# A change to a kernel

A Trainium2 kernel in raw Bass. Each change is traced through the code before it is run; then its result is given, and at the end why.

## The inputs

The reference program's inputs, by name, type and shape:

~~~text
x: float32 [1, 2048, 256]
ctx_1024: float32 [1, 1601, 256]
g_xattn: float32 [1]
g_ffn: float32 [1]
L0_xattn_Wq: float32 [16, 256, 64]
L0_xattn_Wk: float32 [16, 256, 64]
L0_xattn_Wv: float32 [16, 256, 64]
L0_xattn_Wo: float32 [1024, 256]
L0_ffn_w_gate: float32 [768, 256]
L0_ffn_w_up: float32 [768, 256]
L0_ffn_w_down: float32 [256, 768]
~~~

## The kernel

This version passes the check below. Parts that the changes do not touch are left out, as marked.

~~~python
import concourse.bass as bass
from concourse import mybir
from contextlib import ExitStack
import numpy as np
F32 = mybir.dt.float32
F32R = mybir.dt.float32r
I16 = mybir.dt.int16
I32 = mybir.dt.int32
ALU = mybir.AluOpType
ACT = mybir.ActivationFunctionType
AX = mybir.AxisListType
S = 2048
T = 1601
M = 256
H = 16
D = 64
F = 768
BLOCK = 32
P = 128
KT = M // P
FT = F // P
PAIRS = H // 2
CHUNK = 512
CHUNKS = S // CHUNK
TOK = S // P
TT = -(-T // P)
TLAST = T - (TT - 1) * P
TE = T + 1
STEPS = CHUNKS * TT
HALF = 400
MPIECES = [(0, HALF), (HALF, HALF), (2 * HALF, HALF + 2), (TE - HALF - 2, HALF + 2)]
UNITS = (TOK // CHUNKS) * len(MPIECES)
RING = 4
SCALE = float(D) ** -0.5
EPS = 1e-5
ROUND = 1.5 * 2.0 ** 23
QMAX = 2.0 ** 15 - 1
WMAX = 2.0 ** 3 - 1
TINY = 1e-12
SIG = 65536.0
N_TURNED = 24
ACT_TURNED = [0, 2, 4, 6, 8]
DVE_TURNED = [n for n in range(N_TURNED) if n not in ACT_TURNED]
N_WT = 8
N_DN = 3
W_STEPS = 12
WEIGHTS_AT = [i for i in range(1, STEPS) if i % TT not in (2, 9)][:2 * W_STEPS]
TURNED_AT = [38, 39, 40, 47, 48, 49, 50, 51]
LAYERNORM_AT = [36, 37, 40, 44, 48, 50]
ACT_ROUNDS = [0, 1, 3, 4]
X, GATE, UP, GS, OUT = range(5)
OUT3 = ["D3'", "Oa3'", "Ob3'"]
PREP = [f"{k}{n}" for k in "KQV" for n in range(4)]
BEFORE_M = ["K0", "K1", "K2", "K3", "Q0"]
WITHIN_M = {2: "Q1", 6: "V0", 10: "V1", 14: "V2"}
PROLOGUE = BEFORE_M + [WITHIN_M[n] for n in sorted(WITHIN_M)] + ["T0"]
D_AT, OA_AT, OB_AT, T_AT, PREP_AT = 2, 6, 7, 10, (0, 9, 12)
FULL = {}
for _c in range(CHUNKS):
    _d = "3'" if _c == 0 else str(_c - 1)
    FULL.update({TT * _c + _i: _n for _i, _n in (
        (D_AT, "D" + _d), (OA_AT, "Oa" + _d), (OB_AT, "Ob" + _d), (T_AT, f"T{(_c + 1) % CHUNKS}"),
        *((PREP_AT[_k], (["V3+"] + PREP)[3 * _c + _k]) for _k in range(3)))})
FIRST = {i: n for i, n in FULL.items() if n != "Ob3'"}
FIRST.update({D_AT: "Q2+", OA_AT: "Q3+"})
LAST = {i: n for i, n in FULL.items() if n not in PREP + ["T0"]}
LAST.update({i: f"W{n}" for n, i in enumerate(TURNED_AT)})
assert len(LAST) == 4 * CHUNKS + N_WT
TWO_UNITS = [2, 2, 2, 3, 3, 2, 3, 3, 2, 3, 2, 2, 3]
EARLY = sum(TWO_UNITS[-2:])
def desk_order(first=False, last=False):
    return FIRST if first else LAST if last else FULL
def desk_before(p, name):
    def at(order):
        return [order[i] for i in sorted(order)].index(name)
    if isinstance(p, int) and p == -1:
        return PROLOGUE.index(name)
    if isinstance(p, int) and p == 0:
        return len(PROLOGUE) + at(FIRST)
    ahead = len(PROLOGUE) + len(FIRST) - len(FULL)
    if isinstance(p, int) and p == PAIRS:
        return ahead + len(FULL) * (PAIRS - 1) + len(LAST) + OUT3.index(name)
    return p * len(FULL) + (ahead + at(LAST if isinstance(p, int) and p == PAIRS - 1 else FULL))
def prepared(p, name, b):
    return (p, 1 - b) if name.endswith("+") else (p + 1, b)
def units_of_two(d, last=False):
    cycle, n = d // TT, d % TT
    at = EARLY + sum(TWO_UNITS[:n])
    out = [(2 * cycle + 1 + u // UNITS, u % UNITS) for u in range(at, at + TWO_UNITS[n])]
    return [(c, u) for c, u in out if not (last and c >= CHUNKS)]
def quarters_at(d, first=False):
    return [(c, q) for c in range(1 if first else 0, CHUNKS) for q in range(4)
            if (TT * c + D_AT + 1) // 2 + q // 2 == d]
assert sum(TWO_UNITS) == 2 * UNITS
def gated_block(nc, x, ctx, g_xattn, g_ffn, wq, wk, wv, wo, w_gate, w_up, w_down, out):
    whole = ExitStack()
    with whole:
        def sem(name):
            return whole.enter_context(nc.semaphore(name))
        def keep(name, shape, dt=F32):
            return whole.enter_context(nc.sbuf_tensor(name, shape, dt))
        xacc = keep("xacc", [P, TOK, M])
        ident = keep("ident", [P, P])
        ones = keep("ones", [P, D])
        gates = keep("gates", [P, 2])
        tg = keep("tg", [P, 2])
        st = keep("st", [P, TOK, 6])
        mv = keep("mv", [P, TOK, 2])
        sd = keep("sd", [P, TOK])
        rs = keep("rs", [P, TOK])
        epst = keep("epst", [P, 1])
        ones1 = keep("ones1", [1, P])
        hi_x = keep("hi_x", [P, TOK])
        lo_x = keep("lo_x", [P, TOK])
        rsi = keep("rsi", [P, TOK])
        tgs = keep("tgs", [P, 1])
        lanes = keep("lanes", [P, 5, 6])
        part = keep("part", [P, 5])
        big = keep("big", [1, 5])
        unit = keep("unit", [1, 5])
        raw = keep("raw", [1, 5])
        inv = keep("inv", [1, 5])
        sc1 = keep("sc1", [1, 5, 2])
        scb = keep("scb", [P, 5, 2])
        ring = keep("ring", [P, RING, 2 * CHUNK])
        xn = ring[:, :, :].rearrange("p r (a m) -> p (r a) m", m=M)
        att = ExitStack()
        def sb(name, shape, dt=F32):
            return att.enter_context(nc.sbuf_tensor(name, shape, dt))
        def pair_buffers(b):
            q_hi.append(sb(f"q_hi{b}", [P, S], F32R))
            q_lo.append(sb(f"q_lo{b}", [P, S], F32R))
            k_hi.append(sb(f"k_hi{b}", [P, TE], F32R))
            k_lo.append(sb(f"k_lo{b}", [P, TE], F32R))
            v_pair.append(sb(f"v_pair{b}", [P, TT, P]))
        q_hi, q_lo, k_hi, k_lo, v_pair = [], [], [], [], []
        pair_buffers(0)
        xnT = sb("xnT", [P, KT, S])
        ctxT = sb("ctxT", [P, KT, TE])
        pair_buffers(1)
        ctx_nat = [v_pair[b][:, :, :] for b in range(2)]
        psum_p = sb("psum_p", [P, 2, 2 * CHUNK])
        o_sb = sb("o_sb", [P, 2, CHUNK])
        shift = sb("shift", [P, 2, CHUNK], F32R)
        shift_one = sb("shift_one", [P, P], F32R)
        w_qkv = [sb(f"w_{n}", [P, KT, P]) for n in "qkv"]
        w_o = sb("w_o", [P, M])
        mx = sb("mx", [P, 2, TOK // CHUNKS, len(MPIECES)])
        nm = sb("nm", [P, 2 * TOK // CHUNKS])
        nmT = sb("nmT", [2 * TOK // CHUNKS, P], F32R)
        att.close()
        ffn = ExitStack()
        def sf(name, shape, dt=F32):
            return ffn.enter_context(nc.sbuf_tensor(name, shape, dt))
        def one_after_the_other(first, *then):
            with ExitStack() as scope:
                buffer = scope.enter_context(nc.sbuf_tensor(*first))
            others = [sf(*t) for t in then]
            size = [sum(4 // (2 if dt == I16 else 1) * int(np.prod(shape[1:])) for _, shape, dt in ts)
                    for ts in ((first,), then)]
            if size[0] > size[1]:
                sf(first[0] + "_rest", [P, (size[0] - size[1]) // 4])
            return buffer, others
        w_nat, (xq_lo,) = one_after_the_other(("w_nat", [P, 2 * FT, M], F32), ("xq_lo", [P, KT, S], F32R))
        wmax = sf("wmax", [P, 3 * FT * M // BLOCK])
        wsc = sf("wsc", [P, 3 * FT * M // BLOCK])
        winv = sf("winv", [P, 3 * FT * M // BLOCK])
        w_hl, ints = one_after_the_other(("w_hl", [P, 2, 2, KT, F], F32R),
                                         *((f"ints{n}", [P, S], I16) for n in range(4)))
        w_hi, w_lo = w_hl[:, :, 0], w_hl[:, :, 1]
        w_dn = sf("w_dn", [P, FT, M])
        gate = sf("gate", [P, FT, S])
        up = sf("up", [P, FT, S])
        wd_nat = sf("wd_nat", [P, FT, M])
        xq_hi = sf("xq_hi", [P, KT, S], F32R)
        ffn.close()
        xn2 = up[:, FT - 2:, :].rearrange("p a s -> p (a s)").rearrange("p (j m) -> p j m", m=M)
        int_a, int_b = ([ints[2 * m + b][:, :] for b in range(2)] for m in range(2))
        sig = [ring[:, 2 * b:2 * b + 2, :].rearrange("p r n -> p (r n)") for b in range(2)]
        int_s = [s_.bitcast(I32) for s_ in sig]
        sc = [whole.enter_context(nc.psum_tensor(f"scores{b}", [P, 2 * CHUNK], F32)) for b in range(2)]
        mb = whole.enter_context(nc.psum_tensor("mb", [P, 2 * CHUNK], F32))
        ob = whole.enter_context(nc.psum_tensor("ob", [P, CHUNK], F32))
        desk = whole.enter_context(nc.psum_tensor("desk", [P, CHUNK], F32))
        quad = [sc[n // 2][:, (n % 2) * CHUNK:(n % 2 + 1) * CHUNK] for n in range(4)]
        mpair = [t[:, :].rearrange("p (h n) -> p h n", h=2) for t in (mb, sc[0], sc[1])]
        x_in = [sem(f"x_in{c}") for c in range(4)]
        ctx_in, g_in = [sem(f"ctx_in{b}") for b in range(KT)], sem("g_in")
        wq_in, wk_in, wv_in = sem("wq_in"), sem("wk_in"), sem("wv_in")
        wo_in, shift_in = sem("wo_in"), sem("shift_in")
        consts, ident0 = sem("consts"), sem("ident0")
        stats, sd_ready, rs_ready, xn_ready = sem("stats"), sem("sd_ready"), sem("rs_ready"), sem("xn_ready")
        tg_ready, table_in = sem("tg_ready"), sem("table_in")
        turned = sem("turned")
        took_act, took_dve = sem("took_act"), sem("took_dve")
        desk_full, desk_free = sem("desk_full"), sem("desk_free")
        hi_ready, zeroed = sem("hi_ready"), sem("zeroed")
        max_full, max_free, nm_ready = sem("max_full"), sem("max_free"), sem("nm_ready")
        sc_full, exp_done, pv_done = sem("sc_full"), sem("exp_done"), sem("pv_done")
        added, den_inv = sem("added"), sem("den_inv")
        o_copied = sem("o_copied")
        wf_in, w_step = [sem(f"wf_in{n}") for n in range(3)], sem("w_step")
        ln_stats = sem("ln_stats")
        lane_max = sem("lane_max")
        gm_part, gm_row, gm_step, gm_bc, gm_ready = (
            sem(f"gm_{n}") for n in ("part", "row", "step", "bc", "ready"))
        gm_unit = sem("gm_unit")
        x_range, x_dev, x_cen = sem("x_range"), sem("x_dev"), sem("x_cen")
        xq_ready, o_norm = [sem(f"xq_ready{n}") for n in range(2)], sem("o_norm")
        fg_full, fg_free = sem("fg_full"), sem("fg_free")
        g0_int, w_split, x_split = sem("g0_int"), sem("w_split"), sem("x_split")
        g_int, sg_ready, s_int, gs_ready = sem("g_int"), sem("sg_ready"), sem("s_int"), sem("gs_ready")
        u_rnd, gs0_int, gs_int, o_made = sem("u_rnd"), sem("gs0_int"), sem("gs_int"), sem("o_made")
        o_rnd, o_rnd2, o_quant = sem("o_rnd"), sem("o_rnd2"), sem("o_quant")
        wd_full, wd_free = sem("wd_full"), sem("wd_free")
        dn_full, dn_free, y_out = sem("dn_full"), sem("dn_free"), sem("y_out")
        wq_v, wk_v, wv_v = (w.rearrange("(a h) (c p) d -> a p c h d", h=2, p=P) for w in (wq, wk, wv))
        wo_v = wo.rearrange("(a p) n -> a p n", p=P)
        x_v = x[0].rearrange("(j p) m -> p j m", p=P)
        out_v = out[0].rearrange("(j p) m -> p j m", p=P)
        def turned_from(n):
            if n < 8:
                kt, c = n // 4, n % 4
                tiles = range(4 * c, min(4 * c + 4, TT))
                return [(ctx_nat[kt][0:key_tile(t), t, :], key_tile(t)) for t in tiles], ctx_in[kt], 32
            if n < 24:
                kt, c = n % 2, n % 8 // 2
                src = [((xn if n < 16 else xn2)[:, 4 * c + j, kt * P:(kt + 1) * P], P) for j in range(4)]
                return (src, xn_ready, 4 * c + 4) if n < 16 else (src, xq_ready[c % 2], c // 2 + 1)
        def weights_from(n):
            if n < 8:
                base, kt, g = n // 4 * FT, n % 4 // 2, n % 2
                return [w_nat[:, base + 3 * g + j, kt * P:(kt + 1) * P] for j in range(3)], W_STEPS * (n // 4 + 1)
            outs = wd_nat[:, :, :].rearrange("p (o a) m -> p o (a m)", o=M // P)
            return [outs[:, o, k * P:(k + 1) * P]
                    for k in (2 * (n - N_WT), 2 * (n - N_WT) + 1) for o in range(M // P)], 3 * W_STEPS
        def turned_to(n):
            kt, c = (n // 4, n % 4) if n < 8 else (n % 2, n % 8 // 2)
            dst = ctxT if n < 8 else xnT if n < 16 else xq_hi
            if n < 8 and c == 3:
                return ctxT[:, kt, c * CHUNK:T], TLAST, ctxT[:, kt, T:TE]
            return dst[:, kt, c * CHUNK:(c + 1) * CHUNK], CHUNK
        def weights_to(n):
            if n < N_WT:
                return w_hi[:, n // 4, n % 4 // 2, 3 * P * (n % 2):3 * P * (n % 2 + 1)], 3 * P
            return w_dn[:, 2 * (n - N_WT):2 * (n - N_WT) + 2, :].rearrange("p a m -> p (a m)"), CHUNK
        def prologue_bank(name):
            n = PROLOGUE.index(name)
            return mb[:, (n - 2) * CHUNK:(n - 1) * CHUNK] if n in (2, 3) else (desk, ob)[n % 2][:, :]
        def result(j):
            return (quad + [mb[:, 0:CHUNK], mb[:, CHUNK:], ob[:, :], desk[:, :]])[j % 8][:, 0:M]
        def key_tile(t):
            return TLAST if t == TT - 1 else P
        def k_cols(c):
            return c * CHUNK, min(CHUNK, TE - c * CHUNK)
        block = whole.enter_context(nc.Block())
        @block.sync
        def _(sp):
# ... lines 259 to 264 left out
            def load(k, q):
                n = "qkv".index(k)
                for h in range(2):
                    sp.dma_start(w_qkv[n][:, :, h * D:(h + 1) * D], (wq_v, wk_v, wv_v)[n][q, :, :, h, :])\
                      .then_inc((wq_in, wk_in, wv_in)[n], 16)
            def send_shift(p, c):
                sp.wait_ge(desk_free, desk_before(p, f"T{c}") + 1)
                for h in range(2):
                    sp.dma_start(shift[h * D:h * D + 1, c % 2, :].bitcast(F32),
                                 nmT[4 * h:4 * h + 4, :].bitcast(F32)).then_inc(shift_in, 16)
            def window(p, b, first=False, last=False):
                if not last:
                    sp.wait_ge(desk_full, desk_before(p, "V3+") + 1)
                    load("k", p + 1)
                    load("v", p + 1)
                    if first:
                        sp.wait_ge(desk_full, desk_before(p, "Q3+") + 1)
                    load("q", p + 1)
                else:
                    sp.wait_ge(pv_done, p * STEPS)
                    sp.dma_start(w_nat[:, 0:FT, :], w_gate.rearrange("(j p) m -> p j m", p=P)).then_inc(wf_in[0], 16)
                    sp.dma_start(w_nat[:, FT:2 * FT, :], w_up.rearrange("(j p) m -> p j m", p=P)).then_inc(wf_in[1], 16)
                if not first:
                    sp.wait_ge(desk_full, desk_before(p, "Ob3'") + 1)
                    sp.dma_start(w_o[:, :], wo_v[p]).then_inc(wo_in, 16)
                for c in range(1, CHUNKS):
                    send_shift(p, c)
                if not last:
                    send_shift(p, 0)
# ... lines 294 to 302 left out
            send_shift(-1, 0)
            window(0, 0, first=True)
            with sp.Fori(0, PAIRS // 2 - 1) as n:
                window(1 + 2 * n, 1)
# ... lines 307 to 316 left out
        def _(pool):
# ... lines 318 to 331 left out
            def add(p, i):
# ... lines 333 to 335 left out
                acc = psum_p[0:rows, c % 2, :]
                pool.wait_ge(exp_done, p * STEPS + (i + 1))
                if t == 1:
                    if not (isinstance(p, int) and p == 0 and c < 2):
# ... lines 340 to 343 left out
                else:
                    pool.wait_ge(added, p * STEPS + i)
                    nc.gpsimd.tensor_tensor(acc, acc, ring[0:rows, i % RING, :], ALU.add).then_inc(added, 1)
            def window(p):
                for i in range(STEPS):
                    add(p, i)
            window(0)
# ... lines 351 to 362 left out
        def _(act):
            def take_turned(n, dst, cols, extra=None):
                act.wait_ge(turned, n + 1)
                last = nc.scalar.activation(dst, quad[n % 4][:, 0:cols], ACT.Copy)
                if extra is not None:
                    last = nc.scalar.activation(extra, quad[n % 4][:, cols - 1:cols], ACT.Copy)
                last.then_inc(took_act, 1)
            def desk_piece(p, name, b):
                k = name[0]
                n = int(name[1]) if k in "QKVT" else 0
                prologue = isinstance(p, int) and p == -1
                bank = prologue_bank(name) if prologue else desk
                if k in "QK":
                    _, to = prepared(p, name, b)
                    c0, w = (n * CHUNK, CHUNK) if k == "Q" else k_cols(n)
                    act.wait_ge(desk_full, desk_before(p, name) + 1)
                    nc.scalar.activation((q_hi if k == "Q" else k_hi)[to][:, c0:c0 + w], bank[:, 0:w], ACT.Copy)\
                      .then_inc(hi_ready, 1)
                if k == "W":
                    dst, w = weights_to(int(name[1:]))
                    act.wait_ge(desk_full, desk_before(p, name) + 1)
                    nc.scalar.activation(dst, desk[:, 0:w], ACT.Copy)\
                       .then_inc(w_split, 1)
                if k == "V":
                    _, to = prepared(p, name, b)
                    act.wait_ge(desk_full, desk_before(p, name) + 1)
                    if n < 3:
                        nc.scalar.activation(v_pair[to][:, 4 * n:4 * n + 4, :],
                                             bank[:, :].rearrange("p (a d) -> p a d", d=P), ACT.Copy)\
                          .then_inc(desk_free, 1)
                    else:
                        nc.scalar.activation(v_pair[to][0:TLAST, TT - 1, :], bank[0:TLAST, 0:P], ACT.Copy)\
                          .then_inc(desk_free, 1)
                if k == "T":
                    act.wait_ge(desk_full, desk_before(p, name) + 1)
                    if not (isinstance(p, int) and p == -1):
                        act.wait_ge(shift_in, p * (32 * CHUNKS) + 32 * (n or CHUNKS))
                    nc.scalar.activation(nmT[:, :], bank[0:2 * TOK // CHUNKS, 0:P], ACT.Copy).then_inc(desk_free, 1)
# ... lines 401 to 404 left out
            for name in PROLOGUE:
# ... lines 406 to 411 left out
                if name == "Q0":
                    take_turned(8, *turned_to(8))
                desk_piece(-1, name, 0)
            def exp(p, i):
                rows = key_tile(i % TT)
                act.wait_ge(sc_full, p * STEPS + (i + 1))
                if not (isinstance(p, int) and p == 0 and i < RING):
                    act.wait_ge(pv_done, p * STEPS + (i - RING + 1))
                    act.wait_ge(added, p * STEPS + (i - RING + 1))
                nc.scalar.activation(ring[0:rows, i % RING, :], sc[i % 2][0:rows, :], ACT.Exp, scale=SCALE)\
                  .then_inc(exp_done, 1)
            def copy_o(p, c):
                act.wait_ge(pv_done, p * STEPS + TT * (c + 1))
                if c < 2:
                    if not (isinstance(p, int) and p == 0):
                        act.wait_ge(desk_full, desk_before(p - 1, "Ob2") + 1 if c == 0 else desk_before(p, "Ob3'") + 1)
                else:
                    act.wait_ge(desk_full, desk_before(p, f"Ob{c - 2}") + 1)
                nc.scalar.activation(o_sb[:, c % 2, :], ob[:, :], ACT.Copy).then_inc(o_copied, 1)
            def window(p, b, first=False, last=False):
                order = desk_order(first, last)
                for d in range(STEPS // 2):
                    exp(p, 2 * d)
                    exp(p, 2 * d + 1)
                    middle = d and 2 * d % TT == 0
                    if middle:
                        copy_o(p, 2 * d // TT - 1)
                    if 2 * d in order:
                        desk_piece(p, order[2 * d], 1 - b)
                    if (2 * d + 1) % TT == 0:
                        copy_o(p, (2 * d + 1) // TT - 1)
                    if 2 * d + 1 in order:
                        desk_piece(p, order[2 * d + 1], 1 - b)
                copy_o(p, CHUNKS - 1)
            window(0, 0, first=True)
            with act.Fori(0, PAIRS // 2 - 1) as n:
                window(1 + 2 * n, 1)
# ... lines 449 to 461 left out
            def take_product(n):
                dst, m = (gate, n) if n < 4 * FT else (up, n - 4 * FT)
                act.wait_ge(fg_full, n + 1)
                nc.scalar.activation(dst[:, m // 4, m % 4 * CHUNK:(m % 4 + 1) * CHUNK], quad[n % 4], ACT.Copy)\
                   .then_inc(fg_free, 1)
# ... lines 467 to 477 left out
                        act.wait_ge(wd_full, it - (FT - N_DN) + 1)
                        nc.scalar.activation(dst, desk[:, 0:w], ACT.Copy).then_inc(wd_free, 1)
                if it >= 2:
                    act.wait_ge(gs_ready, it - 1)
                if it:
                    nc.scalar.activation(int_a[it % 2], gate[:, it, :], ACT.Copy, scale=scb[:, GATE, 1:2])\
                       .then_inc(g_int, 1)
                    act.wait_ge(g_int, it)
                else:
                    act.wait_ge(g0_int, 1)
                nc.scalar.activation(sig[it % 2], int_a[it % 2], ACT.Sigmoid,
                                     scale=scb[:, GATE, 0:1]).then_inc(sg_ready, 1)
            act.wait_ge(gm_ready, 3)
            for it in range(FT):
                nc.scalar.activation(up[:, it, :], up[:, it, :], ACT.Copy, bias=ROUND,
                                     scale=scb[:, UP, 1:2]).then_inc(u_rnd, 1)
            act.wait_ge(gm_ready, 4)
            for it in range(1, FT):
                if it >= 2:
                    act.wait_ge(o_made, it - 1)
                nc.scalar.activation(int_b[it % 2], gate[:, it, :], ACT.Copy, scale=scb[:, GS, 1:2])\
                  .then_inc(gs_int, 1)
            act.wait_ge(gm_ready, 5)
            for it in ACT_ROUNDS:
                nc.scalar.activation(gate[:, it, :], gate[:, it, :], ACT.Copy, bias=ROUND,
                                     scale=scb[:, OUT, 1:2]).then_inc(o_rnd, 1)
        @block.vector
        def _(dve):
            def layernorm_stats(tiles, base):
                for j in tiles:
                    if base == 0 and j % 4 == 0:
                        dve.wait_ge(x_in[j // 4], 16)
                    nc.vector.bn_stats(st[:, j, :], xacc[:, j, :]).then_inc(ln_stats, 1)
                for j in tiles:
                    dve.wait_ge(ln_stats, base + j + 1)
                    nc.vector.bn_aggr(mv[:, j, :], st[:, j, :]).then_inc(stats, 1)
            def take_turned(n, dst, cols, extra=None):
                dve.wait_ge(turned, n + 1)
                last = nc.vector.tensor_copy(dst, quad[n % 4][:, 0:cols])
                if extra is not None:
                    last = nc.vector.tensor_copy(extra, quad[n % 4][:, cols - 1:cols])
                last.then_inc(took_dve, 1)
            def unit_max(g, n, deep):
                bank = mpair[(g * UNITS + n) % 3] if deep else mpair[0]
                j, u = n // 4, n % 4
                if n == 0 and not (isinstance(g, int) and g == 0):
                    dve.wait_ge(nm_ready, g)
                dve.wait_ge(max_full, g * UNITS + (n + 1))
                nc.vector.tensor_reduce(mx[:, :, j, u], bank[:, :, 0:MPIECES[u][1]], AX.X, ALU.max)\
                  .then_inc(max_free, 1)
                if n == UNITS - 1:
                    dve.wait_ge(max_free, g * UNITS + UNITS)
                    nc.vector.tensor_reduce(nm[:, :], mx[:, :, :, :].rearrange("p h j u -> p (h j) u"), AX.X,
                                            ALU.max, negate=True).then_inc(nm_ready, 1)
            def desk_piece(p, name, b):
                k = name[0]
                if k in "QK":
                    q, to = prepared(p, name, b)
                    n = int(name[1])
                    c0, w = (n * CHUNK, CHUNK) if k == "Q" else k_cols(n)
                    bank = prologue_bank(name) if isinstance(p, int) and p == -1 else desk
                    hi, lo = (q_hi, q_lo) if k == "Q" else (k_hi, k_lo)
                    dve.wait_ge(hi_ready, q * 8 + (PREP.index(name[:2]) + 1))
                    nc.vector.tensor_tensor(lo[to][:, c0:c0 + w], bank[:, 0:w], hi[to][:, c0:c0 + w].bitcast(F32),
                                            ALU.subtract).then_inc(desk_free, 1)
                if k == "O":
                    c, u = int(name[2]), "ab".index(name[1])
                    dve.wait_ge(desk_full, desk_before(p, name) + 1)
                    dst = xacc[:, 4 * c + 2 * u:4 * c + 2 * u + 2, :]
                    bank = mb[:, u * CHUNK:(u + 1) * CHUNK] if isinstance(p, int) and p == PAIRS else desk[:, :]
                    nc.vector.scalar_tensor_tensor(out=dst, in0=bank.rearrange("p (a m) -> p a m", m=M),
                                                   scalar=tg[:, 0:1], in1=dst, op0=ALU.mult, op1=ALU.add)\
                      .then_inc(desk_free, 1)
                if k == "W":
                    n = int(name[1:])
                    hi, w = weights_to(n)
                    lo = w_lo[:, n // 4, n % 4 // 2, 3 * P * (n % 2):3 * P * (n % 2 + 1)]
                    dve.wait_ge(w_split, n + 1)
                    nc.vector.tensor_tensor(lo, desk[:, 0:w], hi.bitcast(F32), ALU.subtract).then_inc(desk_free, 1)
            def normalise(done, q, p, name):
                cols = slice(q * P, (q + 1) * P)
                if q == 0:
                    dve.wait_ge(desk_full, desk_before(p, name) + 1)
                    dve.wait_ge(o_copied, done + 1)
                nc.vector.reciprocal(desk[:, cols], desk[:, cols]).then_inc(den_inv, 1)
                dve.wait_ge(den_inv, done * 4 + (q + 1))
                o = o_sb[:, int(name[1]) % 2, cols]
                op = nc.vector.tensor_tensor(o, o, desk[:, cols], ALU.mult)
                if q == 3:
                    op.then_inc(desk_free, 1)
                elif isinstance(p, int) and p == PAIRS:
                    op.then_inc(o_norm, 1)
            def quantise_weights(step):
                n, k, half = step // W_STEPS, step % W_STEPS // 2, step % 2
                each = FT * M // BLOCK // 2
                blocks = slice((2 * n + half) * each, (2 * n + half + 1) * each)
                first = half * FT // 2 + (n * FT if n < 2 else 0)
                wb = (w_nat if n < 2 else wd_nat)[:, first:first + FT // 2, :].rearrange("p a (k i) -> p (a k) i", i=BLOCK)
                if k == 0:
                    dve.wait_ge(wf_in[n], 16)
                    op = nc.vector.tensor_reduce(wmax[:, blocks], wb, AX.X, ALU.max, apply_absolute_value=True)
                else:
                    dve.wait_ge(w_step, step - 1)
                if k == 1:
                    op = nc.vector.tensor_scalar(wsc[:, blocks], wmax[:, blocks], 1.0 / WMAX, TINY, ALU.mult, ALU.max)
                if k == 2:
                    op = nc.vector.reciprocal(winv[:, blocks], wsc[:, blocks])
                if k == 3:
                    op = nc.vector.tensor_tensor(wb, wb, winv[:, blocks].unsqueeze(2).broadcast_to([P, each, BLOCK]),
                                                 ALU.mult)
                if k == 4:
                    op = nc.vector.tensor_scalar(wb, wb, ROUND, ROUND, ALU.add, ALU.subtract)
                if k == 5:
                    op = nc.vector.tensor_tensor(wb, wb, wsc[:, blocks].unsqueeze(2).broadcast_to([P, each, BLOCK]),
                                                 ALU.mult)
                op.then_inc(w_step, 1)
            def second_layernorm(tiles, p, name):
                dve.wait_ge(desk_free, desk_before(p, name) + 1)
                layernorm_stats(tiles, TOK)
                tiles = slice(tiles[0], tiles[-1] + 1)
                nc.vector.tensor_reduce(hi_x[:, tiles], xacc[:, tiles, :], AX.X, ALU.max).then_inc(x_range, 1)
                nc.vector.tensor_reduce(lo_x[:, tiles], xacc[:, tiles, :], AX.X, ALU.min).then_inc(x_range, 1)
            for n in range(1, 8, 2):
                take_turned(n, *turned_to(n))
            layernorm_stats(range(TOK), 0)
            for name in ("K0", "K1"):
                desk_piece(-1, name, 0)
            dve.wait_ge(sd_ready, 1)
            nc.vector.reciprocal(rs[:, :], sd[:, :]).then_inc(rs_ready, 1)
            dve.wait_ge(rs_ready, 1)
            for j in range(TOK):
                nc.vector.tensor_scalar(xn[:, j, :], xacc[:, j, :], mv[:, j, 0:1], rs[:, j:j + 1],
                                        ALU.subtract, ALU.mult).then_inc(xn_ready, 1)
                if j == 7:
                    take_turned(9, *turned_to(9))
            for name in ("K2", "K3"):
                desk_piece(-1, name, 0)
            for n in range(10, 14):
                take_turned(n, *turned_to(n))
            desk_piece(-1, "Q0", 0)
            for n in range(14, 16):
                take_turned(n, *turned_to(n))
            for n in range(UNITS):
                unit_max(0, n, True)
                if WITHIN_M.get(n) == "Q1":
                    desk_piece(-1, "Q1", 0)
            for n in range(EARLY):
                unit_max(1, n, True)
            def window(p, b, first=False, last=False):
                order = desk_order(first, last)
                for d in range(STEPS // 2):
                    units, quarters = units_of_two(d, last), quarters_at(d, first)
                    def normalise_one():
                        if quarters:
                            c, q = quarters.pop(0)
                            normalise(p * CHUNKS + (c - 1), q, p, "D3'" if c == 0 else f"D{c - 1}")
                    before = quarters and (quarters[0][1] or quarters[0][0] % 2)
                    for chunk, n in units[:1]:
                        unit_max(p * CHUNKS + chunk, n, False)
                    if before:
                        normalise_one()
                    for chunk, n in units[1:2]:
                        unit_max(p * CHUNKS + chunk, n, False)
                    if 2 * d in order:
                        desk_piece(p, order[2 * d], 1 - b)
                    normalise_one()
                    for chunk, n in units[2:]:
                        unit_max(p * CHUNKS + chunk, n, False)
                    normalise_one()
                    if 2 * d + 1 in order:
                        desk_piece(p, order[2 * d + 1], 1 - b)
                    for i in (2 * d, 2 * d + 1):
                        if last and i in WEIGHTS_AT:
                            quantise_weights(WEIGHTS_AT.index(i))
                        if last and i in LAYERNORM_AT:
                            half = LAYERNORM_AT.index(i)
                            second_layernorm(range(2 * half, 2 * half + 2), p, f"Ob{half // 2}")
            dve.wait_ge(tg_ready, 1)
            window(0, 0, first=True)
            with dve.Fori(0, PAIRS // 2 - 1) as n:
                window(1 + 2 * n, 1)
                window(2 + 2 * n, 0)
            window(PAIRS - 1, 1, last=True)
            for q in range(4):
                normalise(PAIRS * CHUNKS - 1, q, PAIRS, "D3'")
            for name in OUT3[1:]:
                desk_piece(PAIRS, name, 0)
                if name[0] == "O":
                    first_tile = TOK - 4 + 2 * "ab".index(name[1])
                    second_layernorm(range(first_tile, first_tile + 2), PAIRS, name)
            def lane_maxima(n, it, src):
                nc.vector.tensor_reduce(lanes[:, n, it:it + 1], src, AX.X, ALU.max,
                                        apply_absolute_value=True).then_inc(lane_max, 1)
            def global_scales(k, n, m):
                dve.wait_ge(gm_row, k + 1)
                nc.vector.tensor_reduce(big[:, n:m], mb[0:1, 0:(m - n) * P].rearrange("a (t p) -> a t p", p=P),
                                        AX.X, ALU.max).then_inc(gm_step, 1)
                dve.wait_ge(gm_step, 5 * k + 1)
                dve.wait_ge(gm_unit, min(k, 2) if k < 4 else 3)
                nc.vector.scalar_tensor_tensor(out=raw[:, n:m], in0=big[:, n:m], scalar=1.0 / QMAX,
                                               in1=unit[:, n:m], op0=ALU.mult, op1=ALU.mult).then_inc(gm_step, 1)
                dve.wait_ge(gm_step, 5 * k + 2)
                nc.vector.tensor_scalar(sc1[:, n:m, 0], raw[:, n:m], TINY, None, ALU.max).then_inc(gm_step, 1)
                dve.wait_ge(gm_step, 5 * k + 3)
                nc.vector.reciprocal(inv[:, n:m], sc1[:, n:m, 0]).then_inc(gm_step, 1)
                dve.wait_ge(gm_step, 5 * k + 4)
                nc.vector.tensor_tensor(sc1[:, n:m, 1], inv[:, n:m], unit[:, n:m], ALU.mult).then_inc(gm_step, 1)
                dve.wait_ge(gm_bc, k + 1)
                nc.vector.tensor_copy(scb[:, n:m, :], mb[:, CHUNK:CHUNK + 2 * (m - n)].rearrange(
                    "p (t a) -> p t a", a=2)).then_inc(gm_ready, 1)
                dve.wait_ge(gm_ready, k + 1)
            def largest(n, m, count, tiles):
                dve.wait_ge(lane_max, count)
                nc.vector.tensor_reduce(part[:, n:m], lanes[:, n:m, 0:tiles], AX.X, ALU.max).then_inc(gm_part, 1)
            dve.wait_ge(sd_ready, 2)
            nc.vector.reciprocal(rs[:, :], sd[:, :]).then_inc(rs_ready, 1)
            dve.wait_ge(x_range, 16)
            nc.vector.tensor_tensor(hi_x[:, :], hi_x[:, :], mv[:, :, 0], ALU.subtract).then_inc(x_dev, 1)
            nc.vector.tensor_tensor(lo_x[:, :], mv[:, :, 0], lo_x[:, :], ALU.subtract).then_inc(x_dev, 1)
            dve.wait_ge(x_dev, 2)
            nc.vector.tensor_tensor(hi_x[:, :], hi_x[:, :], lo_x[:, :], ALU.max).then_inc(x_dev, 1)
            dve.wait_ge(x_dev, 3)
            dve.wait_ge(rs_ready, 2)
            nc.vector.tensor_tensor(hi_x[:, :], hi_x[:, :], rs[:, :], ALU.mult).then_inc(x_dev, 1)
            dve.wait_ge(x_dev, 4)
            nc.vector.tensor_reduce(part[:, X:X + 1], hi_x[:, :], AX.X, ALU.max).then_inc(gm_part, 1)
            global_scales(0, X, X + 1)
            nc.vector.tensor_scalar(rsi[:, :], rs[:, :], scb[:, X, 1:2], None, ALU.mult).then_inc(x_dev, 1)
            dve.wait_ge(x_dev, 5)
            for c in range(4):
                for j in range(4 * c, 4 * c + 4):
                    nc.vector.tensor_scalar(xn2[:, j, :], xacc[:, j, :], mv[:, j, 0:1], rsi[:, j:j + 1],
                                            ALU.subtract, ALU.mult).then_inc(x_cen, 1)
            nc.vector.tensor_copy(unit[:, GATE:GATE + 1], sc1[:, X, 0:1]).then_inc(gm_unit, 1)
            for n in range(16, N_TURNED):
                hi, cols = turned_to(n)
                lo = xq_lo[:, n % 2, n % 8 // 2 * CHUNK:(n % 8 // 2 + 1) * CHUNK]
                dve.wait_ge(x_split, n - 15)
                nc.vector.scalar_tensor_tensor(out=lo, in0=quad[n % 4], scalar=ROUND, in1=hi.bitcast(F32),
                                               op0=ALU.subtract, op1=ALU.subtract).then_inc(took_dve, 1)
            for it in range(FT):
                quantise_weights(2 * W_STEPS + 2 * it)
                quantise_weights(2 * W_STEPS + 2 * it + 1)
                dve.wait_ge(fg_free, 4 * (it + 1))
                lane_maxima(GATE, it, gate[:, it, :])
            largest(GATE, GATE + 1, FT, FT)
            global_scales(1, GATE, GATE + 1)
            nc.vector.tensor_scalar(int_a[0], gate[:, 0, :], scb[:, GATE, 1:2], None, ALU.mult).then_inc(g0_int, 1)
            dve.wait_ge(g0_int, 1)
            def gate_sigmoid(it):
                dve.wait_ge(s_int, it + 1)
                nc.vector.scalar_tensor_tensor(out=gate[:, it, :], in0=int_s[it % 2], scalar=SIG - 1,
                                               in1=int_a[it % 2], op0=ALU.min, op1=ALU.mult).then_inc(gs_ready, 1)
                dve.wait_ge(gs_ready, it + 1)
                lane_maxima(GS, it, gate[:, it, :])
            for it in range(FT):
                dve.wait_ge(fg_free, 4 * FT + 4 * (it + 1))
                lane_maxima(UP, it, up[:, it, :])
                if it < FT - 2:
                    gate_sigmoid(it)
            largest(UP, UP + 1, 3 * FT - 2, FT)
            nc.vector.tensor_copy(unit[:, UP:UP + 1], sc1[:, X, 0:1])
            nc.vector.tensor_scalar(unit[:, GS:GS + 1], sc1[:, GATE, 0:1], 1.0 / SIG, None, ALU.mult)\
              .then_inc(gm_unit, 1)
            gate_sigmoid(FT - 2)
            global_scales(2, UP, UP + 1)
            gate_sigmoid(FT - 1)
            largest(GS, GS + 1, 3 * FT, FT)
            global_scales(3, GS, GS + 1)
            nc.vector.tensor_scalar(int_b[0], gate[:, 0, :], scb[:, GS, 1:2], None, ALU.mult).then_inc(gs0_int, 1)
            dve.wait_ge(gs0_int, 1)
            for it in range(FT):
                g = gate[:, it, :]
                dve.wait_ge(u_rnd, it + 1)
                if it:
                    dve.wait_ge(gs_int, it)
                nc.vector.scalar_tensor_tensor(out=g, in0=up[:, it, :], scalar=ROUND, in1=int_b[it % 2],
                                               op0=ALU.subtract, op1=ALU.mult).then_inc(o_made, 1)
                dve.wait_ge(o_made, it + 1)
                lane_maxima(OUT, it, g)
            largest(OUT, OUT + 1, 4 * FT, FT)
            nc.vector.tensor_tensor(unit[:, OUT:OUT + 1], sc1[:, UP, 0:1], sc1[:, GS, 0:1], ALU.mult)\
              .then_inc(gm_unit, 1)
            global_scales(4, OUT, OUT + 1)
            nc.vector.tensor_scalar(tgs[:, :], tg[:, 1:2], scb[:, OUT, 0:1], None, ALU.mult).then_inc(gm_unit, 1)
            for it in range(FT):
                g = gate[:, it, :]
                if it in ACT_ROUNDS:
                    dve.wait_ge(o_rnd, ACT_ROUNDS.index(it) + 1)
                else:
                    nc.vector.tensor_scalar(g, g, scb[:, OUT, 1:2], ROUND, ALU.mult, ALU.add).then_inc(o_rnd2, 1)
                    dve.wait_ge(o_rnd2, it + 1 - sum(1 for t in ACT_ROUNDS if t < it))
                nc.vector.tensor_scalar(g, g, ROUND, None, ALU.subtract).then_inc(o_quant, 1)
            dve.wait_ge(gm_unit, 4)
            for j in range(TOK):
                dve.wait_ge(dn_full, j + 1)
                nc.vector.scalar_tensor_tensor(out=xacc[:, j, :], in0=result(j), scalar=tgs[:, :],
                                               in1=xacc[:, j, :], op0=ALU.mult, op1=ALU.add).then_inc(dn_free, 1)
        @block.tensor
        def _(pe):
            def mm(out_, lhsT, rhs, start=True, stop=True):
                return nc.tensor.matmul(out_, lhsT, rhs, start=start, stop=stop)
            def copied_out(n):
                if n in ACT_TURNED:
                    pe.wait_ge(took_act, ACT_TURNED.index(n) + 1)
                else:
                    pe.wait_ge(took_dve, DVE_TURNED.index(n) + 1)
            def turn(n):
                src, ready, value = turned_from(n)
                pe.wait_ge(ready, value)
                if n >= 4:
                    copied_out(n - 4)
                at = 0
                for ap, rows in src:
                    last = nc.tensor.transpose(quad[n % 4][:, at:at + rows], ap, ident[0:rows, 0:rows])
                    at += rows
                last.then_inc(turned, 1)
            def desk_piece(p, name, b):
                k = name[0]
                n = int(name[1:].rstrip("'+")) if k in "QKVTDW" else 0
                bank = prologue_bank(name) if isinstance(p, int) and p == -1 else desk
                if k in "QKV":
                    q, _ = prepared(p, name, b)
                    if n == 0:
                        pe.wait_ge({"Q": wq_in, "K": wk_in, "V": wv_in}[k], q * 32 + 32)
                if k == "W":
                    src, value = weights_from(n)
                    pe.wait_ge(w_step, value)
                if k == "D":
                    done = p * STEPS + (0 if name.endswith("'") else TT * (n + 1))
                    pe.wait_ge(added, done)
                if k == "O":
                    n = int(name[2])
                    if not name.endswith("'"):
                        pe.wait_ge(wo_in, p * 16 + 16)
                if k == "T":
                    pe.wait_ge(nm_ready, p * CHUNKS + ((n or CHUNKS) + 1))
                if k == "W":
                    pe.wait_ge(desk_free, desk_before(p, name))
                    for j, ap in enumerate(src):
                        last = nc.tensor.transpose(desk[:, j * P:(j + 1) * P], ap, ident[:, :])
                elif not (isinstance(p, int) and p == -1):
                    pe.wait_ge(desk_free, desk_before(p, name))
                elif name[0] in "VT":
                    pe.wait_ge(desk_free, desk_before(p, name))
                elif desk_before(p, name) >= 4:
                    pe.wait_ge(desk_free, desk_before(p, name) - 3)
                if k in "QK":
                    src, w = (xnT, w_qkv[0]) if k == "Q" else (ctxT, w_qkv[1])
                    c0, cols = (n * CHUNK, CHUNK) if k == "Q" else k_cols(n)
                    for kt in range(KT):
                        last = mm(bank[:, 0:cols], w[:, kt, :], src[:, kt, c0:c0 + cols], kt == 0, kt == KT - 1)
                if k == "V":
                    for t in range(4 * n, min(4 * n + 4, TT)):
                        rows = key_tile(t)
                        for kt in range(KT):
                            last = mm(bank[0:rows, (t % 4) * P:(t % 4 + 1) * P], ctxT[:, kt, t * P:t * P + rows],
                                      w_qkv[2][:, kt, :], kt == 0, kt == KT - 1)
                if k == "T":
                    last = nc.tensor.transpose(bank[0:2 * TOK // CHUNKS, 0:P], nm[:, :], ident[:, :])
                if k == "D":
                    for h in range(2):
                        last = mm(desk[h * D:(h + 1) * D, :], ones[:, :],
                                  psum_p[:, int(name[1]) % 2, h * CHUNK:(h + 1) * CHUNK])
                if k == "O":
                    for j in range(2):
                        tok = (2 * "ab".index(name[1]) + j) * P
                        last = mm(desk[:, j * M:(j + 1) * M], o_sb[:, n % 2, tok:tok + P], w_o[:, :])
                last.then_inc(desk_full, 1)
# ... lines 847 to 862 left out
            def scores(p, i, b):
# ... lines 864 to 869 left out
                else:
                    pe.wait_ge(exp_done, p * STEPS + (i - 1))
                keys, qs = slice(t * P, t * P + rows), slice(c * CHUNK, (c + 1) * CHUNK)
                for n in range(4):
# ... lines 874 to 879 left out
            def values(p, i, b):
                c, t = i // TT, i % TT
                rows = key_tile(t)
                pe.wait_ge(exp_done, p * STEPS + (i + 1))
                if isinstance(p, int) and p == 0 and i == 0:
                    pe.wait_ge(desk_free, len(PROLOGUE))
                elif t == 0:
                    pe.wait_ge(o_copied, p * CHUNKS + c)
                for h in range(2):
                    last = mm(ob[h * D:(h + 1) * D, :], v_pair[b][0:rows, t, h * D:(h + 1) * D],
                              ring[0:rows, i % RING, h * CHUNK:(h + 1) * CHUNK], t == 0, t == TT - 1)
                last.then_inc(pv_done, 1)
            def window(p, b, first=False, last=False):
                order = desk_order(first, last)
                for d in range(STEPS // 2):
                    units = units_of_two(d, last)
                    def unit(chunk, n):
                        ahead = (p, chunk) if chunk < CHUNKS else (p + 1, chunk - CHUNKS)
                        unit_scores(*ahead, n, b if chunk < CHUNKS else 1 - b, False)
                    for u in units[:1]:
                        unit(*u)
                    scores(p, 2 * d, b)
                    scores(p, 2 * d + 1, b)
                    for u in units[1:2]:
                        unit(*u)
                    middle = d and 2 * d % TT == 0
                    if middle:
                        values(p, 2 * d - 1, b)
                    if 2 * d in order:
                        desk_piece(p, order[2 * d], 1 - b)
                    if d and not middle:
                        values(p, 2 * d - 1, b)
                    values(p, 2 * d, b)
                    for u in units[2:]:
                        unit(*u)
                    if 2 * d + 1 in order:
                        desk_piece(p, order[2 * d + 1], 1 - b)
                values(p, STEPS - 1, b)
            pe.wait_ge(consts, 1)
            for n in range(8):
                turn(n)
            for c, name in enumerate(BEFORE_M[:-1]):
                copied_out(4 + c)
                desk_piece(-1, name, 0)
            turn(8)
            turn(9)
            copied_out(8)
            copied_out(9)
            desk_piece(-1, BEFORE_M[-1], 0)
            for n in range(10, 16):
                turn(n)
            copied_out(15)
            for n in range(UNITS):
                unit_scores(0, 0, n, 0, True)
                if n in WITHIN_M:
                    desk_piece(-1, WITHIN_M[n], 0)
            for n in range(EARLY):
                unit_scores(0, 1, n, 0, True)
            desk_piece(-1, "T0", 0)
            pe.wait_ge(zeroed, 4)
            window(0, 0, first=True)
            with pe.Fori(0, PAIRS // 2 - 1) as n:
                window(1 + 2 * n, 1)
                window(2 + 2 * n, 0)
            window(PAIRS - 1, 1, last=True)
            desk_piece(PAIRS, "D3'", 0)
            for u in range(2):
                if u == 0:
# ... lines 948 to 954 left out
            def find_scales(k, n, m):
                pe.wait_ge(gm_part, k + 1)
                for t in range(n, m):
                    last = mm(mb[0:1, (t - n) * P:(t - n + 1) * P], part[:, t:t + 1], ident[:, :])
                last.then_inc(gm_row, 1)
                pe.wait_ge(gm_step, 5 * k + 5)
                mm(mb[:, CHUNK:CHUNK + 2 * (m - n)], ones1[0:1, :],
                   sc1[0:1, n:m, :].rearrange("a t c -> a (t c)")).then_inc(gm_bc, 1)
# ... lines 963 to 967 left out
            def product(n):
                m, it, c = n // (4 * FT), n % (4 * FT) // 4, n % 4
                if n >= 4:
                    pe.wait_ge(fg_free, n - 3)
                terms = [(w, x_, kt) for kt in range(KT) for w, x_ in ((w_hi, xq_hi), (w_lo, xq_hi), (w_hi, xq_lo))]
                for k, (w, x_, kt) in enumerate(terms):
                    last = mm(quad[n % 4], w[:, m, kt, it * P:(it + 1) * P],
                              x_[:, kt, c * CHUNK:(c + 1) * CHUNK], k == 0, k == len(terms) - 1)
                last.then_inc(fg_full, 1)
# ... lines 977 to 995 left out
            def down(j, it):
                last = mm(result(j), gate[:, it, j * P:(j + 1) * P], w_dn[:, it, :], it == 0, it == FT - 1)
                if it == FT - 1:
                    last.then_inc(dn_full, 1)
# ... lines 1000 to 1007 left out
_INS = ["x", "ctx_1024", "g_xattn", "g_ffn", "L0_xattn_Wq", "L0_xattn_Wk", "L0_xattn_Wv", "L0_xattn_Wo",
        "L0_ffn_w_gate", "L0_ffn_w_up", "L0_ffn_w_down"]
def kernel(**inputs):
# ... lines 1011 to 1014 left out
    for name in _INS:
        a = np.ascontiguousarray(inputs[name])
        arrays[f"in_{name}"] = a
        args.append(nc.dram_tensor(f"in_{name}", a.shape, mybir.dt.from_np(a.dtype), kind="ExternalInput").ap())
    args.append(nc.dram_tensor("out_0", (1, S, M), F32, kind="ExternalOutput").ap())
# ... lines 1020 to 1023 left out
~~~

## The check

Each version is built for the chip and then run in the instruction-level simulator with its race detector on. The run must end, and the outputs must be finite and agree with the reference within bounds. A version can fail by a data race, a semaphore race, a deadlock, NaN or inf, wrong values, a read of memory that it has not written, or a refusal by the build. The simulator fills memory that was never written with NaN and refuses most reads of bytes that still belong to an earlier tile.

## Change 1, to the kernel above

~~~diff
--- before.py
+++ after.py
@@ -45,7 +45,7 @@
 N_DN = 3
 W_STEPS = 12
 WEIGHTS_AT = [i for i in range(1, STEPS) if i % TT not in (2, 9)][:2 * W_STEPS]
-TURNED_AT = [38, 39, 40, 47, 48, 49, 50, 51]
+TURNED_AT = [38, 39, 40, 44, 48, 49, 50, 51]
 LAYERNORM_AT = [36, 37, 40, 44, 48, 50]
 ACT_ROUNDS = [0, 1, 3, 4]
 X, GATE, UP, GS, OUT = range(5)
@@ -54,7 +54,7 @@
 BEFORE_M = ["K0", "K1", "K2", "K3", "Q0"]
 WITHIN_M = {2: "Q1", 6: "V0", 10: "V1", 14: "V2"}
 PROLOGUE = BEFORE_M + [WITHIN_M[n] for n in sorted(WITHIN_M)] + ["T0"]
-D_AT, OA_AT, OB_AT, T_AT, PREP_AT = 2, 6, 7, 10, (0, 9, 12)
+D_AT, OA_AT, OB_AT, T_AT, PREP_AT = 2, 7, 8, 10, (0, 9, 12)
 FULL = {}
 for _c in range(CHUNKS):
     _d = "3'" if _c == 0 else str(_c - 1)
@@ -66,7 +66,7 @@
 LAST = {i: n for i, n in FULL.items() if n not in PREP + ["T0"]}
 LAST.update({i: f"W{n}" for n, i in enumerate(TURNED_AT)})
 assert len(LAST) == 4 * CHUNKS + N_WT
-TWO_UNITS = [2, 2, 2, 3, 3, 2, 3, 3, 2, 3, 2, 2, 3]
+TWO_UNITS = [2, 2, 2, 3, 3, 2, 3, 3, 2, 2, 3, 2, 3]
 EARLY = sum(TWO_UNITS[-2:])
 def desk_order(first=False, last=False):
     return FIRST if first else LAST if last else FULL
@@ -625,6 +625,7 @@
                 unit_max(1, n, True)
             def window(p, b, first=False, last=False):
                 order = desk_order(first, last)
+                held = None if first else (p - 1, FULL[STEPS - 1], b)
                 for d in range(STEPS // 2):
                     units, quarters = units_of_two(d, last), quarters_at(d, first)
                     def normalise_one():
@@ -634,6 +635,8 @@
                     before = quarters and (quarters[0][1] or quarters[0][0] % 2)
                     for chunk, n in units[:1]:
                         unit_max(p * CHUNKS + chunk, n, False)
+                    if held:
+                        desk_piece(*held)
                     if before:
                         normalise_one()
                     for chunk, n in units[1:2]:
@@ -644,14 +647,15 @@
                     for chunk, n in units[2:]:
                         unit_max(p * CHUNKS + chunk, n, False)
                     normalise_one()
-                    if 2 * d + 1 in order:
-                        desk_piece(p, order[2 * d + 1], 1 - b)
+                    held = (p, order[2 * d + 1], 1 - b) if 2 * d + 1 in order else None
                     for i in (2 * d, 2 * d + 1):
                         if last and i in WEIGHTS_AT:
                             quantise_weights(WEIGHTS_AT.index(i))
                         if last and i in LAYERNORM_AT:
                             half = LAYERNORM_AT.index(i)
                             second_layernorm(range(2 * half, 2 * half + 2), p, f"Ob{half // 2}")
+                if last:
+                    desk_piece(*held)
             dve.wait_ge(tg_ready, 1)
             window(0, 0, first=True)
             with dve.Fori(0, PAIRS // 2 - 1) as n:
~~~

### Trace

1. Hunks in order.
 - `TURNED_AT`: fourth entry 47 becomes 44, so W3 moves in `LAST`. Touches `desk`, `w_hl`, `w_split`, `desk_free`.
 - `OA_AT, OB_AT`: 6, 7 become 7, 8. Moves the O pieces, and Q3+ in `FIRST`.
 - `TWO_UNITS`: entries 9 and 10 swap (3,2 becomes 2,3). Moves one maximum unit between trips; touches `mb`, `max_full`, `max_free`.
 - DVE `window`: an odd-step desk piece is stored in `held` and done in the next trip, after the first `unit_max`. The last one carries over to the next window as `(p - 1, FULL[STEPS - 1], b)`, or is done after the loop if `last`.

2. Do the step tables still hold distinct keys? TT = 13, STEPS = 52. `LAST` keeps 0 (V3+), 2, 7, 8, 10, 15, 20, 21, 23, 28, 33, 34, 36, 41, 46, 47 (T0 at 49 dropped): 16 entries. The W steps 38, 39, 40, 44, 48, 49, 50, 51 hit none of them, so 24 entries satisfy the assert. In `FULL`, offsets 7 and 8 miss 0, 9, 10, 12. The build gets past this.

3. Does the `TWO_UNITS` swap keep counts? The sum is 32 and the last two still give EARLY = 5. Within a cycle, trip 9 takes units 27-28 and trip 10 takes 29-31. The last unit of chunk 2 (31) therefore falls in d=10, before T2 at step 23 (d=11); chunk 4's falls in d=23, before T0 at 49 (d=24). `nm` is rewritten at d=10 only after PE has finished a unit issued later than T1 (step 10, d=5), and matmuls complete in program order as the Trainium skill's TensorE page states. Closed by `dve.wait_ge(max_full, ...)`.

4. Is the carried-over `held` right? STEPS-1 = 51 has offset 12 in chunk 3, so the name is entry 11 of `["V3+"] + PREP`, that is V2. DVE's `desk_piece` has branches for Q/K, O and W only, so the carried call issues nothing, including for p = 7. In the last window the final held piece is W7, done by `if last: desk_piece(*held)`. No piece is lost.

5. Can a deferred odd piece block the next trip? Take K2 at 13: ACT makes hi at d=6; DVE at d=7 does its first `unit_max`, then K2. PE at d=7 issues unit 0, scores, unit 1, values, and only then D0 at 15, which waits on `desk_free` for K2. The first unit's `max_full` does not need K2. For Q0 at 25 and Q1 at 26, DVE does unit 0, then Q0, then Q1, while PE's Q1 comes after its own unit 0. No cycle there.

6. First window: Q3+ at 7 (d=3) is finished by DVE at d=4, and chunk 3 units first appear at u=32, d=11. Q2+ at 2 is awaited by PE's `desk_free` wait for Q3+ at d=3, before unit 16 at d=4. The body of `unit_scores` is left out, but these printed waits already order it.

7. O pieces and `copy_o`: `copy_o(p,1)` at d=13 waits for Ob3' at 8; `copy_o(p,2)` at d=19 for Ob0 at 21; chunk 3's, at the window's end, for Ob1 at 34. But step 21 is d=10, so it is well before d=19. Layernorm at 48 needs Ob2 at 47: held from d=23, done early in d=24, ahead of `second_layernorm`. Satisfied.

8. Are W3's sources and destination ready earlier? `weights_from(3)` needs `w_step` 12. `WEIGHTS_AT` has its 12th entry at 14 and its 24th at 29, so the sources are ready by 44. W0 already writes the same `w_hl` allocation at 38, so the memory reuse does not newly begin with W3.

9. Is `desk` free for W3 at 44? The preceding piece in `LAST` is D2 at 41. Its `desk_free` increment comes only from `if q == 3: op.then_inc(desk_free, 1)`. For c=3, `quarters_at` gives (39+3)//2 = 21: quarters 0 and 1 at d=21, quarters 2 and 3 at d=22. Step 44 is 2*22, in the very trip that finishes the normalisation.

10. Run DVE at d=22 in the last window (p=7, 1-b=0). `quarters` = [(3,2),(3,3)]. `before` = `quarters[0][1]` = 2, true, so `normalise_one()` pops quarter 2. Then `if 2 * d in order: desk_piece(p, order[44], ...)` issues W3. Only after that does the next `normalise_one()` pop quarter 3. Could quarter 3 have been taken earlier? At d=21 the list is only quarters 0 and 1; lists are formed per trip. No.

11. Follow the waits. DVE's W3 first does `dve.wait_ge(w_split, n + 1)`, value 4. The increments of `w_split` come one per W piece from ACT; W0, W1, W2 (38, 39, 40) give 3. The fourth is ACT's W3 copy, which waits `desk_full >= desk_before(p, "W3") + 1`. That increment belongs to PE's W3 transposes, behind `pe.wait_ge(desk_free, desk_before(p, name))`. That count includes D2, whose release is quarter 3 on DVE, queued behind DVE's W3. The Trainium skill describes VectorE as strict FIFO, so quarter 3 cannot pass the waiting instruction.

12. Could another increment fill `desk_free`? Later desk pieces on PE come after W3 in its queue; every earlier piece contributes its own one. D2's is exactly the missing one. The cycle is DVE W3 → ACT W3 → PE W3 → DVE quarter 3. Formerly W3 stood at 47 in d=23, with no quarters left in that trip.

13. Other even pieces in quarter trips: d=2 (step 4), d=9 (18) and d=15 (30) have none. At d=1, 8, 14, 21 the even entries are D3', none, D1, none, and D issues nothing on DVE. Only step 44 collides.

14. Forecast: the deferral, the O shift and the unit swap appear sound. Moving W3 to 44 puts its DVE half before quarter 3 of D2, so all schedules should stop in the last window with the engines waiting on `w_split`, `desk_full` and `desk_free`. No value or memory fault is expected ahead of it.

Verdict before the run: it deadlocks (chance of passing: 3 in 100).

### Result

The version deadlocked.

~~~text
DeadlockException: Deadlock detected!
simulate(): machine quiescent with 53 timeline(s) still parked — deadlock:
  core 0 I-1028: parked on SemWait { wait: SyncWait { sync_type: semaphore, id: 131, ant_name: Some("exp_done"), wait_mode: sem_ge_imm, wait_value: Some(411), wait_reg: None }, receive_overhead_ns: 8 }
  core 0 I-213: parked on SemWait { wait: SyncWait { sync_type: semaphore, id: 123, ant_name: Some("desk_full"), wait_mode: sem_ge_imm, wait_value: Some(232), wait_reg: None }, receive_overhead_ns: 0 }
  core 0 I-2416: parked on SemWait { wait: SyncWait { sync_type: semaphore, id: 123, ant_name: Some("desk_full"), wait_mode: sem_ge_imm, wait_value: Some(223), wait_reg: None }, receive_overhead_ns: 8 }
  core 0 I-4174: parked on SemWait { wait: SyncWait { sync_type: semaphore, id: 157, ant_name: Some("w_split"), wait_mode: sem_ge_imm, wait_value: Some(4), wait_reg: None }, receive_overhead_ns: 7 }
[cut]
~~~

## Trying a fix

Steps 9 to 12 found it. `w_split` 4 is the vector engine's W3, `desk_full` 223 is ACT's W3 copy, and `exp_done` 411 fits Pool's add 46. The `desk_full` 232 wait is likely left-out SP code; the tensor engine's line is cut. W3 must follow quarter 3.

~~~diff
--- before.py
+++ after.py
@@ -46,5 +46,5 @@
 W_STEPS = 12
 WEIGHTS_AT = [i for i in range(1, STEPS) if i % TT not in (2, 9)][:2 * W_STEPS]
-TURNED_AT = [38, 39, 40, 44, 48, 49, 50, 51]
+TURNED_AT = [38, 39, 40, 45, 48, 49, 50, 51]
 LAYERNORM_AT = [36, 37, 40, 44, 48, 50]
 ACT_ROUNDS = [0, 1, 3, 4]
~~~

Step 45 is free, so `LAST` keeps 24 entries and its order. W3's vector half is now held until d=23, after D2's quarter 3 has released `desk`. Step 47 belongs to Ob2 and cannot be used. Oa2 at 46 follows W3 on every engine, and the last window has no units left there. The remaining risk is a second fault in the deferral or unit swap, hidden behind left-out waits. Chance of passing: 90 in 100.

The patched version passed the check.

The run confirms that moving W3 from 44 to 45 cures the deadlock in the simulator; the patched version was not run on a chip. It gives up one step of W3's earlier place. The deferral and unit swap passed only together. "W3 must follow quarter 3" is too strong: W3 could also precede D2 at 41, if W0 to W2 moved earlier with it, since steps 38 to 40 are theirs and `w_split` counts the W pieces in order. "On every engine" is false: ACT has no Oa2 piece. The `desk_full` 232 reading is a guess at left-out lines.

## Why change 1 failed

The rule is the code's program order plus the Trainium skill's strict FIFO for VectorE: a wait must not stand ahead of the release that it depends on in the same queue. In the starting kernel W3 stood at 47, in d = 23, after quarter 3 in d = 22; that placing alone kept the order. A chip would hang too; not run there.

The trace in hindsight. The forecast was right. Steps 9 to 12 decided it, with step 10 setting W3 ahead of quarter 3 in DVE's order. The `desk_free` wait in steps 11 and 14 is in the printed code but not among the message lines shown, which are cut. Step 6 touched the left-out `unit_scores`, but the verdict does not rest on it. The patched version passed with the deferral, the offsets 7 and 8 and the `TWO_UNITS` swap intact, which agrees in the simulator with steps 3 to 7.

To carry over. When a piece moves in a schedule table shared by several engines, list every release that its waits need, directly or through another engine, in whatever trip it stands. Then check that no in-order engine issues one of these releases behind its own wait for the moved piece.
